# A change to a kernel

A Trainium2 kernel in raw Bass. Each change is traced through the code before it is run; then its result is given, and at the end why.

## The inputs

From the reference program:

~~~python
kernel_name = 'mk_xattn_seq_d1_seqx_r2_432b35'
~~~

The reference program's inputs, by name, type and shape:

~~~text
x: float32 [16, 256, 512]
ctx_1024: float32 [16, 256, 512]
fside_BxSx2_0: float32 [16, 256, 2]
fside_BxS2x2_0: float32 [16, 256, 2]
mask_BxS2_bf1: bool [16, 256]
L0_xattn_q_norm_g: float32 [512]
L0_xattn_q_norm_b: float32 [512]
L0_xattn_kv_norm_g: float32 [512]
L0_xattn_kv_norm_b: float32 [512]
L0_xattn_in_proj_w: float32 [1536, 512]
L0_xattn_in_proj_b: float32 [1536]
L0_xattn_out_proj_w: float32 [512, 512]
L0_xattn_out_proj_b: float32 [512]
L0_xattn_spatial_scale: float32 [16]
L0_xattn_spatial_offset: float32 [16]
L0_xattn_mlp_norm_g: float32 [512]
L0_xattn_mlp_norm_b: float32 [512]
L0_xattn_mlp_w1: float32 [2048, 512]
L0_xattn_mlp_b1: float32 [2048]
L0_xattn_mlp_w2: float32 [512, 2048]
L0_xattn_mlp_b2: float32 [512]
~~~

## The kernel

This version passes the check below. Parts that the changes do not touch are left out, as marked.

~~~python
import itertools
from contextlib import ExitStack
import concourse.bass as bass
from concourse import mybir
F32 = mybir.dt.float32
F16 = mybir.dt.float16
BF16 = mybir.dt.bfloat16
U8 = mybir.dt.uint8
ALU = mybir.AluOpType
ACT = mybir.ActivationFunctionType
AX = mybir.AxisListType
P = 128
# ... lines 13 to 23 left out
        self.engine, self.reached = engine, {}
    def wait_ge(self, sem, value):
        if value > self.reached.get(id(sem), 0):
            self.reached[id(sem)] = value
            self.engine.wait_ge(sem, value)
def due(slot, first, every, count):
    k, rest = divmod(slot - first, every)
    return (k,) if rest == 0 and 0 <= k < count else ()
def build_block(nc, x, ctx, tok_xy, q_xy, mask, w_qkv, w_o, w_1, w_2, cols, b_o, b_2, sp_scale, sp_offset, out, w2_dram):
    B, L, D = x.shape
    T = ctx.shape[1]
    H = sp_scale.shape[1]
    HD = D // H
    FF = w_1.shape[1]
    KT = D // P
    LC, TC = L // P, T // P
    HG, HPG = H // 4, 4
    MT = FF // P
# ... lines 42 to 47 left out
    with es:
        ARENA, ARENA_END = 16512, 229344
        at, top = {}, [ARENA]
        def sb(name, shape, dt, off=None):
            size = mybir.dt.size(dt)
            for n in shape[1:]:
                size *= n
            if off is None:
                off = top[0]
                top[0] += (size + 31) // 32 * 32
                assert top[0] <= ARENA_END, (name, top[0])
            at[name] = off
            return nc.alloc_sbuf_tensor_at(name, shape, dt, offset=off)
        SOFT_RING, NAT_RING, PT_RING, STACK_RING, DIST_RING, X1_RING, U_RING, HID_RING, W2_RING = 6, 4, 6, 2, 2, 6, 2, 2, 3
        CH, XT_RING, C_STAGES = 4, 3, 3
        cols_sb = sb("cols", [P, cols.shape[1]], F32)
# ... lines 64 to 71 left out
        neg_max = sb("neg_max", [P, SOFT_RING, LC], F32)
        shift = sb("shift", [P, 6], F32)
        row_sum = sb("row_sum", [P, SOFT_RING, LC], F32)
# ... lines 75 to 82 stand in the diff
        norm = sb("norm", [P, 13], F32)
        inv = sb("inv", [P, 13], F32)
        gain = sb("gain", [P, 3, KT], F32)
        gain_1 = sb("gain_1", [P, 4, KT], F32)
        b_scale = sb("b_scale", [P, 2], F32)
        factor = sb("factor", [P, 5], F32)
        up_scale = sb("up_scale", [P, 4], F32)
        w_2_scale = sb("w_2_scale", [P, 4], F32)
# ... lines 91 to 97 stand in the diff
        b_o_sb = sb("b_o", [P, D], F32)
        b_2_sb = sb("b_2", [P, D], F32)
        w_sec = [sb(f"w_{n}", [P, 2, KT, D], F16) for n in "qkvo"]
        w_1_sb = sb("w_1", [P, 2, KT, FF], F16)
        w_2_sb = sb("w_2", [P, W2_RING, 2, D], F16)
        raw = sb("raw", [P, 4, D], F32)
        x1_n = sb("x1_n", [P, D], F32)
        x_nat = sb("x_nat", [P, 2, 2, D], F16)
# ... lines 106 to 111 left out
        v_parts = sb("v_parts", [P, 2, TC, 2, D], F16)
        pT_whole = sb("pT_whole", [P, PT_RING, TC, L], F32, at["pT"])
        v_whole = sb("v_whole", [P, 2, TC, D], F32, at["v_parts"])
        dist = sb("dist", [P, DIST_RING, LC, T], F32)
        attnT = sb("attnT", [P, 2, 2, HG, L], F16)
        x1 = sb("x1", [P, X1_RING, D], F32)
        h_nat = sb("h_nat", [P, 2, 2, D], F16)
        tok_rows = sb("tok_rows", [P, 2, T], F32, at["h_nat"])
        hT = sb("hT", [P, 2, 2, 2 * KT, P], F16)
        u = sb("u", [P, U_RING, CH, L], F32)
# ... lines 122 to 129 stand in the diff
        row_q = sb("row_q", [P, P], F32, at["h_nat"] + 2 * D * 2)
        rows_1 = sb("rows_1", [P, D], F32, at["x1"] + (KT + 1) * D * 4)
        bias_v = sb("bias_v", [P, KT, P], F32, at["x1"] + KT * D * 4)
        mask_u8 = sb("mask_u8", [B, T], U8, at["x1"] + (KT + 1) * D * 4)
        cols_sq = sb("cols_sq", [P, cols.shape[1]], F32, at["x1"] + (KT + 1) * D * 4 + T)
        mask_row = sb("mask_row", [B, T], F16, at["x1"] + (KT + 1) * D * 4 + 2 * T)
        def bank(name):
            return es.enter_context(nc.psum_tensor(name, [P, 512], F32))
# ... lines 138 to 141 left out
        ps_up = [bank("ps_up0"), bank("ps_up1")]
        ps_down = [bank("ps_down0"), bank("ps_down1")]
        def sem(name):
            return es.enter_context(nc.semaphore(name))
        def sems(name, count):
            return [sem(f"{name}{i}") for i in range(count)]
        DMA = 16
        G_Q, B_Q, G_KV, B_KV, B_IN, G_M, B_M, B_1 = 0, 4, 8, 12, 16, 28, 32, 36
        SEC_Q, SEC_K, SEC_V, SEC_O = range(4)
        ITEM, GROUP, BATCH = 1, HPG, H
        W1, W2 = range(2)
        N_CHUNKS = MT // CH
# ... lines 154 to 163 left out
        N_STEPS = B * MT
        FIRST_SLOT, LAST_SLOT = -32, DOWN + N_STEPS + 4
        s_cols, s_small, s_bo, s_b2, s_mask, s_id = [sem(n) for n in ("s_cols", "s_small", "s_bo", "s_b2", "s_mask", "s_id")]
        s_raw, s_st, s_ag, s_ve, s_rs, s_ap = sems("s_raw", 4), sem("s_st"), sem("s_ag"), sem("s_ve"), sem("s_rs"), sem("s_ap")
        s_xhi, s_xlo, s_xt = sem("s_xhi"), sem("s_xlo"), sems("s_xt", 4)
        s_qk, s_qkhi, s_qklo, s_stack = sem("s_qk"), sem("s_qkhi"), sem("s_qklo"), sems("s_stack", STACK_RING)
        s_v, s_vhi, s_vlo = sem("s_v"), sem("s_vhi"), sem("s_vlo")
        s_xy, s_sq, s_d2, s_dist, s_mrow = sem("s_xy"), sem("s_sq"), sem("s_d2"), sem("s_dist"), sem("s_mrow")
        s_bias, s_score, s_max, s_exp, s_one, s_inv, s_phi, s_plo = [
            sem(n) for n in ("s_bias", "s_score", "s_max", "s_exp", "s_one", "s_inv", "s_phi", "s_plo")]
        s_pnorm, s_turn, s_whole = sem("s_pnorm"), sem("s_turn"), sem("s_whole")
        s_pt, s_pv, s_ahi, s_alo = sems("s_pt", PT_RING), sem("s_pv"), sem("s_ahi"), sem("s_alo")
        s_res, s_xbo, s_o, s_x1, s_xb2 = sems("s_res", X1_RING), sem("s_xbo"), sem("s_o"), sem("s_x1"), sem("s_xb2")
        s_hst, s_hag, s_hve, s_hrs, s_hap = [sem(n) for n in ("s_hst", "s_hag", "s_hve", "s_hrs", "s_hap")]
        s_hhi, s_hlo, s_ht = sem("s_hhi"), sem("s_hlo"), sems("s_ht", 2)
        s_m1, s_u, s_gelu, s_hidhi, s_hidlo, s_m2, s_out = [
# ... lines 180 to 187 stand in the diff
        s_gram, s_spread, s_top = sem("s_gram"), sem("s_spread"), sem("s_top")
# ... lines 189 to 202 stand in the diff
        def p_unit(G):
            return 1.0 if G < FIRST_HG else 1.0 / P_SCALE
        def n_hi(w, k):
# ... lines 206 to 212 left out
        def n_qk(G, which):
            return 2 * G + which + 1
        def n_stack(G):
# ... lines 216 to 222 stand in the diff
            return (s_vhi, n_half(b, tt)) if b < 2 else (s_vlo, n_half(b, tt) - FIRST_TILES)
        vo_uses = []
        for slot in range(FIRST_SLOT, LAST_SLOT):
# ... lines 226 to 236 left out
        x_rows = x.rearrange("b (c p) d -> (b c) p d", p=P)
        c_rows = ctx.rearrange("b (c p) d -> (b c) p d", p=P)
        out_rows = out.rearrange("b (c p) d -> (b c) p d", p=P)
# ... lines 240 to 249 stand in the diff
        mask_kept = stack[97:97 + B, 0, 0, 0, :]
        def row_of(sec):
            return row_q if sec == SEC_Q else row_kv
# ... lines 253 to 260 left out
        def at_tile(slot, steady, *early):
            for b, slots in enumerate(early):
                yield from ((b, n) for n in range(4) if slot == slots[n])
            for n in range(4):
                for b in due(slot, steady[n] + BATCH * len(early), BATCH, B - len(early)):
                    yield b + len(early), n
        def at_pair(slot, steady, *early):
            for b, slots in enumerate(early):
                yield from ((b, which) for which in range(2) if slot == slots[which])
            for which in range(2):
                for b in due(slot, steady[which] + BATCH * len(early), BATCH, B - len(early)):
                    yield b + len(early), which
# ... lines 273 to 285 left out
        def qk_bias(G, which):
            sec = SEC_Q if which else SEC_K
            return bias_qkv[:, sec * KT + G % HG:sec * KT + G % HG + 1]
        def w_src(sec):
            src = w_o if sec == SEC_O else w_qkv[:, sec * D:(sec + 1) * D]
            return src.rearrange("(k p) n -> p k n", p=P)
        def c_half(n, half_of):
            if n < N_CHUNKS:
                rows = w_1[2 * half_of * P:(2 * half_of + 2) * P, n * D:(n + 1) * D]
            else:
                m = KT * (n - N_CHUNKS) + 2 * half_of
                rows = w_2[m * P:(m + 2) * P, :]
# ... lines 298 to 305 stand in the diff
            return w_2_sb[:, s % W2_RING, :, :].bitcast(F32).rearrange("p w n -> p (w n)")
        def sync_program(engine):
            e, gate = engine, Gate(engine)
# ... lines 309 to 311 left out
            def load_coordinates(b):
                gate.wait_ge(s_sq, 4 * b)
                gate.wait_ge(s_ht[0], DMA * (b - 2))
                e.dma_start(tok_rows[:], tok_xy[b:b + 1].to_broadcast([P, 2, T])).then_inc(s_xy, DMA)
# ... lines 316 to 345 left out
            def h_turn(b, tt):
                gate.wait_ge(s_hlo, n_half(b, tt))
                gate.wait_ge(s_m1, MT * (b - 1))
                gate.wait_ge(s_wlo, n_piece(2 * N_CHUNKS - 3, KT - 1))
# ... lines 350 to 356 stand in the diff
                gate.wait_ge(s_store[ring], DMA * (t // X1_RING))
                e.dma_start(x1[:, ring, :], x_rows[t]).then_inc(s_res[ring], DMA)
            def load_w2(s):
                ring = s % W2_RING
                gate.wait_ge(s_w2st[ring], DMA * ((MT - 1 - ring) // W2_RING + 1))
                gate.wait_ge(s_m2, s - W2_RING + 1)
                e.dma_start(w2_stage(s), w2_dram[s % MT]).then_inc(s_w2[ring], DMA)
            def store_out(t):
                gate.wait_ge(s_out, t + 1)
                e.dma_start(out_rows[t], x1[:, t % X1_RING, :]).then_inc(s_store[t % X1_RING], DMA)
            def load_weight(sec):
                e.dma_start(w_stage[sec][:], w_src(sec)).then_inc(s_w[sec - SEC_V], DMA)
            def load_quarters(sec):
                for k in range(KT):
                    e.dma_start(w_stage[sec][:, k, :], w_src(sec)[:, k, :]).then_inc((s_wk if sec == SEC_K else s_wq)[k], DMA)
            def load_chunk(n, half_of):
                if n >= C_STAGES:
                    gate.wait_ge(s_wlo, n_piece(n - C_STAGES, 2 * half_of + 1))
                    gate.wait_ge(s_brow, 3 + min(n - C_STAGES + 1, N_CHUNKS))
                dst = c_stage[n % C_STAGES][:, 2 * half_of:2 * half_of + 2, :]
                e.dma_start(dst, c_half(n, half_of)).then_inc(s_wc[n % C_STAGES][half_of], DMA)
            def store_w2(s):
                gate.wait_ge(s_wlo, n_piece(N_CHUNKS, s))
                e.dma_start(w2_dram[s], w2_stage(s)).then_inc(s_w2st[s % W2_RING], DMA)
            def load_small():
                e.dma_start(scale_neg[:], sp_scale.to_broadcast([P, H])).then_inc(s_small, DMA)
                e.dma_start(offset_sb[:], sp_offset.to_broadcast([P, H])).then_inc(s_small, DMA)
# ... lines 384 to 386 left out
            def load_out_bias():
                e.dma_start(b_o_sb[:], b_o.to_broadcast([P, D])).then_inc(s_bo, DMA)
            def load_mlp_bias():
                e.dma_start(b_2_sb[:], b_2.to_broadcast([P, D])).then_inc(s_b2, DMA)
# ... lines 391 to 436 left out
        def tensor_program(engine):
            e, gate = engine, Gate(engine)
            def weight_bias(sec):
                gate.wait_ge(s_cols, DMA)
                b_ln = B_Q if sec == SEC_Q else B_KV
                if sec == SEC_V:
                    gate.wait_ge(s_row, ROW_Q)
                for k in range(KT):
                    if sec == SEC_V:
                        gate.wait_ge(s_w[0], DMA)
                    else:
                        gate.wait_ge((s_wk if sec == SEC_K else s_wq)[k], DMA)
                    for q in range(KT):
                        mm = e.matmul(ps_bias[sec][32 * q:32 * q + 1, 0:P], cols_sb[:, b_ln + k:b_ln + k + 1], w_stage[sec][:, k, q * P:(q + 1) * P],
                                      start=(k == 0), stop=(k == KT - 1))
                mm.then_inc(s_brow)
            def turn_bias(sec):
                gate.wait_ge(s_row, AT[sec] + 1)
                gate.wait_ge(s_id, ID_EYE)
                e.transpose(bias_turned(ps_bias[sec], 1), row_of(sec)[0:ROWS, :], ident[0:ROWS, 0:ROWS]).then_inc(s_bturn)
            def turn_bias_1():
                gate.wait_ge(s_row, ROW_1)
                for c in range(N_CHUNKS):
                    mm = e.transpose(bias_turned(ps_bias_1, c), rows_1[0:ROWS, c * P:(c + 1) * P], ident[0:ROWS, 0:ROWS])
                mm.then_inc(s_bturn)
            def w1_bias(c, k):
                gate.wait_ge(s_wc[c % C_STAGES][k // 2], n_staged(c))
                for q in range(KT):
                    mm = e.matmul(ps_bias_1[32 * q:32 * q + 1, c * P:(c + 1) * P], cols_sb[:, B_M + k:B_M + k + 1], staged(c, k)[:, q * P:(q + 1) * P],
                                  start=(k == 0), stop=(k == KT - 1))
                if k == KT - 1:
                    mm.then_inc(s_brow)
            def value_bias_out():
                gate.wait_ge(s_bcol, BIAS_V)
                gate.wait_ge(s_w[1], DMA)
                for k in range(KT):
                    mm = e.matmul(ps_pv[:], bias_v[:, k, :], w_stage[SEC_O][:, k, :], start=(k == 0), stop=(k == KT - 1))
                mm.then_inc(s_brow_o)
            def column_totals():
                gate.wait_ge(s_colsum, 1)
                gate.wait_ge(s_id, ID_ONES)
# ... lines 478 to 520 stand in the diff
                    b, hg = divmod(G, HG)
                    for which, sec in ((0, SEC_K), (1, SEC_Q)):
                        for tt in range(LC):
                            gate.wait_ge(s_xt[2 * which + tt], DMA * (b + 1))
                        gate.wait_ge(s_qklo, n_qk(G, which) - 1)
                        gate.wait_ge(s_wlo, AT[sec] + 1)
                        for k in range(KT):
                            for wp, xp in PASSES:
                                last = (k, wp, xp) == (KT - 1,) + PASSES[-1]
                                mm = e.matmul(ps_qk[:, which * L:(which + 1) * L], w_sec[sec][:, wp, k, hg * P:(hg + 1) * P],
                                              xT_of(b, which)[:, :, xp * KT + k, :], start=(k, wp, xp) == (0, 0, 0), stop=last)
                                if last:
                                    mm.then_inc(s_qk)
                                yield
            def vo_project():
                for use in vo_uses:
                    kind, b, tt = use
                    if kind == "v":
                        gate.wait_ge(s_xt[tt], DMA * (b + 1))
                        gate.wait_ge(s_wlo, AT[SEC_V] + 1)
                    else:
                        gate.wait_ge(s_alo, 4 * b + 4)
                        gate.wait_ge(s_wlo, AT[SEC_O] + 1)
                    gate.wait_ge(*vo_empty(use))
                    for k in range(KT):
                        for xp, wp in PASSES:
                            first, last = (k, xp, wp) == (0, 0, 0), (k, xp, wp) == (KT - 1,) + PASSES[-1]
                            if kind == "v":
                                mm = e.matmul(ps_vo[:], xT_of(b, 0)[:, tt, xp * KT + k, :],
                                              w_sec[SEC_V][:, wp, k, :], start=first, stop=last)
                            else:
                                mm = e.matmul(ps_vo[:], attnT[:, b % 2, xp, k, tt * P:(tt + 1) * P],
                                              w_sec[SEC_O][:, wp, k, :], start=first, stop=last)
                            if last:
                                mm.then_inc(s_v if kind == "v" else s_o)
                            yield
            def scores(i):
# ... lines 558 to 561 left out
                for lc in range(LC):
                    mm = e.matmul(ps_s[:, lc * T:(lc + 1) * T], stack[0:97, ring, j, query, lc * P:(lc + 1) * P],
                                  stack[0:97, ring, j, 1 - query, :], start=True, stop=True)
                mm.then_inc(s_score)
            def turn(i):
# ... lines 567 to 570 left out
                for tc in range(TC):
                    for lc in range(LC):
                        at_col = tc * L + lc * P
                        mm = e.transpose(ps_down[i % 2][:, at_col:at_col + P], soft[:, ring, lc, tc * P:(tc + 1) * P], ident[:])
                mm.then_inc(s_turn)
            def attend_whole(G):
# ... lines 577 to 581 left out
                for tc in range(TC):
                    for j in range(HPG):
                        h = hg * HPG + j
                        mm = e.matmul(ps_pv[32 * j:32 * j + 32, 0:L], v_whole[:, b, tc, h * HD:(h + 1) * HD],
                                      pT_whole[:, (4 * G + j) % PT_RING, tc, :], start=(tc == 0), stop=(tc == TC - 1))
                mm.then_inc(s_pv)
            def attend(G):
# ... lines 589 to 594 left out
                for n, (tc, pp, vp) in enumerate(rounds):
                    for j in range(HPG):
                        h = hg * HPG + j
                        mm = e.matmul(ps_pv[32 * j:32 * j + 32, 0:L], v_parts[:, b % 2, tc, vp, h * HD:(h + 1) * HD],
                                      pT[:, (4 * G + j) % PT_RING, pp * LC * TC + tc:(pp + 1) * LC * TC:TC, :],
                                      start=(n == 0), stop=(n == len(rounds) - 1))
                mm.then_inc(s_pv)
            def mlp_up(s):
                b, m = divmod(s, MT)
                for tt in range(LC):
                    gate.wait_ge(s_ht[tt], DMA * (b + 1))
                gate.wait_ge(s_wlo, n_piece(N_CHUNKS - 1, KT - 1))
                gate.wait_ge(s_u, s - 1)
                gate.wait_ge(s_n2, N_W)
                gate.wait_ge(s_bcol, BIAS_1)
                for k in range(KT):
                    for wp, xp in PASSES:
                        mm = e.matmul(ps_up[s % 2][:, 0:L], w_1_sb[:, wp, k, m * P:(m + 1) * P], hT[:, b % 2, :, xp * KT + k, :],
                                      start=(k, wp, xp) == (0, 0, 0), stop=(k, wp, xp) == (KT - 1,) + PASSES[-1])
                mm.then_inc(s_m1)
            def mlp_down(s):
                b, m = divmod(s, MT)
                chunk, i = divmod(s, CH)
# ... lines 618 to 624 stand in the diff
                    for hp, wp in PASSES:
                        mm = e.matmul(ps_down[tt][:], hid[:, chunk % HID_RING, i, hp, tt * P:(tt + 1) * P], w_2_sb[:, s % W2_RING, wp, :],
                                      start=(m == 0 and (hp, wp) == PASSES[0]), stop=(m == MT - 1 and (hp, wp) == PASSES[-1]))
                mm.then_inc(s_m2)
            def clear_rows():
                e.matmul(ps_bias_1[:], w_sec[SEC_K][:, HI, 0, 0:P], w_sec[SEC_K][:, HI, 0, :], start=True, stop=True)
# ... lines 631 to 634 left out
            def keep_busy(bank, count):
                gate.wait_ge(s_wlo, AT[SEC_K] + 1)
                for _ in range(count):
                    e.matmul(bank[:], w_sec[SEC_K][:, HI, 0, 0:P], w_sec[SEC_K][:, HI, 0, :], start=True, stop=True)
            STEPS = KT * len(PASSES)
            SLOT_STEPS = 14
            VO_FILL = 6
            qk, vo, vo_ready = qk_project(), vo_project(), 0
            for slot in range(FIRST_SLOT, LAST_SLOT + 1):
# ... lines 644 to 646 left out
                for at_slot, count in ((-30, 1), (-28, 1), (-8, 8), (-6, 6)):
                    if slot == at_slot:
# ... lines 649 to 651 left out
                for i in due(slot, 3, ITEM, FIRST):
                    turn(i)
                for sec, at_slot in ((SEC_K, -31), (SEC_Q, -29), (SEC_V, -3)):
                    if slot == at_slot:
# ... lines 656 to 660 left out
                for s in due(slot, UP, ITEM, N_STEPS):
                    mlp_up(s)
                for which in range(2):
                    for G in due(slot, QK_PROJ + 2 * which, GROUP, N_HG):
                        for _ in range(STEPS):
                            next(qk)
# ... lines 667 to 673 stand in the diff
                if slot == -6:
                    turn_bias(SEC_Q)
                if slot == 1:
# ... lines 677 to 686 stand in the diff
                    vo_ready += STEPS * len(due(slot, V_PROJ[tt], BATCH, B))
                    vo_ready += STEPS * len(due(slot, O_PROJ[tt], BATCH, B))
                vo_done = min(VO_FILL, vo_ready)
                for _ in range(vo_done):
                    next(vo)
                vo_ready -= vo_done
                for G in due(slot, 8, GROUP, FIRST_HG):
                    attend_whole(G)
                for G in due(slot, 9 + GROUP * FIRST_HG, GROUP, N_HG - FIRST_HG):
                    attend(FIRST_HG + G)
                for i in due(slot, UP, ITEM, N_ITEMS - 1 - UP):
# ... lines 698 to 704 stand in the diff
                    keep_busy(ps_down[slot % 2], max(0, SLOT_STEPS - taken))
                for s in due(slot, DOWN, ITEM, N_STEPS):
                    mlp_down(s)
        def scalar_program(engine):
            e, gate = engine, Gate(engine)
# ... lines 710 to 727 stand in the diff
                    gate.wait_ge(s_bturn, ROW_K)
                e.activation(row_of(sec)[0:ROWS, :], bias_rows(ps_bias[sec]), ACT.Copy).then_inc(s_row)
            def bias_rows_1():
                gate.wait_ge(s_brow, 3 + N_CHUNKS)
                gate.wait_ge(s_mkept, DMA)
                gate.wait_ge(s_colsum, 1)
                e.activation(rows_1[0:ROWS, :], ps_bias_1[0:ROWS, :], ACT.Copy).then_inc(s_row)
            def weight_hi(sec, pieces):
                gate.wait_ge(s_gs, GAINED_Q if sec == SEC_Q else GS[AT[sec]])
                for k in pieces:
                    scale = factor[:, 2:3] if sec == SEC_O else gain[:, sec, k:k + 1]
                    e.activation(w_sec[sec][:, HI, k, :], w_stage[sec][:, k, :], ACT.Copy, scale=scale).then_inc(s_whi)
            def w1_hi(c, k):
                gate.wait_ge(s_gs, GS[AT_W1 + c])
                gate.wait_ge(s_wlo, 2)
                gate.wait_ge(s_brow, 2)
                e.activation(w_1_sb[:, HI, k, c * D:(c + 1) * D], staged(c, k), ACT.Copy, scale=gain_1[:, c, k:k + 1]).then_inc(s_whi)
            def w2_hi(s):
                c, m = divmod(s, CH)
                gate.wait_ge(s_gs, GS[AT_W2 + c])
                gate.wait_ge(s_w2st[s % W2_RING], DMA * (s // W2_RING))
                e.activation(w_2_sb[:, s % W2_RING, HI, :], staged(N_CHUNKS + c, m), ACT.Copy, scale=w_2_scale[:, c:c + 1]).then_inc(s_whi)
# ... lines 750 to 765 left out
            def exps(i):
# ... lines 767 to 769 left out
                for lc in range(LC):
                    gate.wait_ge(s_max, 2 * i + lc + 1)
                    e.activation(soft[:, ring, lc, :], soft[:, ring, lc, :], ACT.Exp, scale=-1.0, bias=neg_max[:, ring, lc:lc + 1],
                                 accum_out=row_sum[:, ring, lc:lc + 1]).then_inc(s_exp)
# ... lines 774 to 801 left out
            def up_out(s):
# ... lines 803 to 808 left out
                e.activation(u[:, chunk % U_RING, i, :], ps_up[s % 2][:, 0:L], ACT.Identity, scale=up_scale[:, chunk % N_CHUNKS:chunk % N_CHUNKS + 1],
                             bias=bias_1[:, s % MT:s % MT + 1]).then_inc(s_u)
            def mlp_gelu(chunk):
                gate.wait_ge(s_u, CH * (chunk + 1))
                tile = u[:, chunk % U_RING, :, :]
                e.activation(tile, tile, ACT.Gelu).then_inc(s_gelu)
            for slot in range(FIRST_SLOT, LAST_SLOT + 1):
# ... lines 816 to 828 left out
                for i in due(slot, 0, ITEM, N_ITEMS):
# ... lines 830 to 837 left out
                for s in due(slot, UP, ITEM, N_STEPS):
# ... lines 839 to 842 left out
                for sec, at_slot in ((SEC_K, -24), (SEC_Q, -24), (SEC_V, 0)):
                    if slot == at_slot:
                        bias_row(sec)
                if slot == 17:
                    bias_rows_1()
                for sec, at_slot in ((SEC_K, -25), (SEC_Q, -20), (SEC_V, -3)):
                    if slot == at_slot:
# ... lines 850 to 863 stand in the diff
                    for b in after_first(slot, -1 + c, 7 + c):
                        dist_square(b, c)
                for step in due(slot, 2, ITEM, MT):
                    w1_hi(*divmod(step, KT))
                for s in due(slot, 18, ITEM, MT):
                    w2_hi(s)
                for chunk in due(slot, UP + CH - 1, CH, B * N_CHUNKS):
# ... lines 871 to 873 left out
        def vector_program(engine):
            e, gate = engine, Gate(engine)
            def column_sums():
                gate.wait_ge(s_colsq, 1)
                e.tensor_reduce(sums[:, 0:13], cols_sq[:].rearrange("p (s k) -> p s k", k=KT), AX.X, ALU.add).then_inc(s_colsum)
            def mix_columns():
                gate.wait_ge(s_tot, 1)
                for n, (g, shift) in enumerate(((2, 3), (0, 1), (7, 8))):
                    e.scalar_tensor_tensor(out=mix[:, n:n + 1], in0=ps_tot[:, shift:shift + 1], scalar=1.0 / D, in1=sums[:, g:g + 1],
                                           op0=ALU.mult, op1=ALU.add).then_inc(s_mix)
# ... lines 884 to 898 stand in the diff
                if w in BIASED:
                    bias = {AT[s]: s for s in (SEC_K, SEC_Q, SEC_V)}.get(w, 5 + w - AT_W1)
                    gate.wait_ge(s_mix, 4)
                    e.tensor_scalar(mine, square, bias_d[:, bias:bias + 1], TINY, ALU.add, ALU.max).then_inc(s_n2)
                else:
                    e.tensor_scalar(mine, square, TINY, None, ALU.max).then_inc(s_n2)
            def gains(w):
                gate.wait_ge(s_pow, w + 1)
# ... lines 907 to 909 left out
                if w < AT[SEC_O]:
                    sec = {AT[s]: s for s in (SEC_K, SEC_Q, SEC_V)}[w]
                    g = G_Q if sec == SEC_Q else G_KV
                    e.tensor_scalar(gain[:, sec, :], cols_sb[:, g:g + KT], my_inv, W_SCALE, ALU.mult, ALU.mult).then_inc(s_gs)
                    if sec != SEC_V:
                        e.tensor_scalar(b_scale[:, sec:sec + 1], my_inv, A_SCALE, None, ALU.mult).then_inc(s_gs)
                elif w == AT[SEC_O]:
                    e.tensor_scalar(factor[:, 2:3], my_inv, W_SCALE_WIDE, None, ALU.mult).then_inc(s_gs)
                    e.scalar_tensor_tensor(out=factor[:, 3:4], in0=mine, scalar=1.0 / (A_SCALE * W_SCALE_WIDE),
                                           in1=norm[:, AT[SEC_V]:AT[SEC_V] + 1], op0=ALU.mult, op1=ALU.mult).then_inc(s_gs)
                elif w < AT_W2:
                    c = w - AT_W1
                    e.tensor_scalar(gain_1[:, c, :], cols_sb[:, G_M:G_M + KT], my_inv, W_SCALE_WIDE, ALU.mult, ALU.mult).then_inc(s_gs)
                    if c == N_CHUNKS - 1:
                        e.tensor_scalar(up_scale[:], norm[:, AT_W1:AT_W2], 1.0 / (H_SCALE * W_SCALE_WIDE), None, ALU.mult).then_inc(s_gs)
                else:
                    c = w - AT_W2
                    e.tensor_scalar(w_2_scale[:, c:c + 1], my_inv, W_SCALE_WIDE, None, ALU.mult).then_inc(s_gs)
            def score_factors():
                key, query = slice(AT[SEC_K], AT[SEC_K] + 1), slice(AT[SEC_Q], AT[SEC_Q] + 1)
                e.scalar_tensor_tensor(out=factor[:, 0:1], in0=norm[:, query], scalar=-SCORE_SCALE / A_SCALE ** 2,
                                       in1=norm[:, key], op0=ALU.mult, op1=ALU.mult).then_inc(s_gs)
                e.scalar_tensor_tensor(out=factor[:, 1:2], in0=inv[:, query], scalar=A_SCALE ** 2 / SCORE_SCALE,
                                       in1=inv[:, key], op0=ALU.mult, op1=ALU.mult).then_inc(s_gs)
            def hidden_norm():
                e.tensor_tensor(hid_norm[:, 0, :], norm[:, AT_W2:N_W], norm[:, AT_W1:AT_W2], ALU.mult).then_inc(s_n2)
                gate.wait_ge(s_n2, N_W + 1)
                e.tensor_tensor(hid_norm[:, 1, :], hid_norm[:, 0, :], hid_norm[:, 0, :], ALU.mult).then_inc(s_n2)
                gate.wait_ge(s_n2, N_W + 2)
                e.tensor_reduce(norm2[:, N_W:N_W + 1], hid_norm[:, 1, :], AX.X, ALU.add).then_inc(s_n2)
                gate.wait_ge(s_n2, N_W + 3)
                e.tensor_scalar(norm2[:, N_W:N_W + 1], norm2[:, N_W:N_W + 1], TINY, None, ALU.max).then_inc(s_n2)
            def hidden_scales():
                gate.wait_ge(s_pow, N_W + 1)
                e.reciprocal(inv[:, N_W:N_W + 1], norm[:, N_W:N_W + 1]).then_inc(s_invw)
                gate.wait_ge(s_invw, N_W + 1)
                e.tensor_scalar(hid_scale[:], norm[:, AT_W2:N_W], inv[:, N_W:N_W + 1], A_SCALE, ALU.mult, ALU.mult).then_inc(s_gs)
                e.tensor_scalar(factor[:, 4:5], norm[:, N_W:N_W + 1], 1.0 / (A_SCALE * W_SCALE_WIDE), None, ALU.mult).then_inc(s_gs)
            def small_negate():
                gate.wait_ge(s_small, 3 * DMA)
                e.tensor_scalar(q_neg[:], q_neg[:], -1.0, None, ALU.mult).then_inc(s_cst)
            def small_scale():
                gate.wait_ge(s_gs, GS[AT[SEC_Q]])
                e.tensor_scalar(scale_neg[:], scale_neg[:], factor[:, 1:2], -1.0, ALU.mult, ALU.mult).then_inc(s_cst)
                e.tensor_scalar(offset_sb[:], offset_sb[:], factor[:, 1:2], None, ALU.mult).then_inc(s_cst)
            def bias_column(sec):
                part = slice(sec * KT, (sec + 1) * KT)
                gate.wait_ge(s_bturn, AT[sec] + 1)
                e.tensor_tensor(bias_qkv[:, part], bias_columns(ps_bias[sec], 1), cols_sb[:, B_IN + sec * KT:B_IN + (sec + 1) * KT], ALU.add).then_inc(s_bcol)
                gate.wait_ge(s_bcol, 2 * AT[sec] + 1)
                gate.wait_ge(s_gs, GAINED_Q if sec == SEC_Q else GS[AT[sec]])
# ... lines 961 to 967 stand in the diff
                gate.wait_ge(s_tv, 1)
                e.tensor_copy(bias_v[:], bias_qkv[:, part].rearrange("p (k o) -> p k o", o=1).to_broadcast([P, KT, P])).then_inc(s_bcol)
            def bias_out():
# ... lines 971 to 973 left out
            def bias1_columns():
                gate.wait_ge(s_bturn, ROW_1)
                turned = ps_bias_1[:].rearrange("p (m r) -> p m r", m=MT)[:, :, 0]
                e.tensor_tensor(bias_1[:], turned, cols_sb[:, B_1:B_1 + MT], ALU.add).then_inc(s_bcol)
            def weight_lo(sec, pieces):
                for k in pieces:
                    gate.wait_ge(s_whi, n_hi(AT[sec], k))
                    scale = factor[:, 2:3] if sec == SEC_O else gain[:, sec, k:k + 1]
                    sub = e.scalar_tensor_tensor(out=w_sec[sec][:, LO, k, :], in0=w_stage[sec][:, k, :], scalar=scale,
# ... lines 983 to 985 left out
            def w1_lo(c, k):
                gate.wait_ge(s_whi, n_hi(AT_W1 + c, k))
# ... lines 988 to 990 left out
                e.scalar_tensor_tensor(out=w_1_sb[:, LO, k, c * D:(c + 1) * D], in0=staged(c, k), scalar=gain_1[:, c, k:k + 1],
                                       in1=w_1_sb[:, HI, k, c * D:(c + 1) * D], op0=ALU.mult, op1=ALU.subtract).then_inc(s_wlo)
            def w2_lo(s):
                c, m = divmod(s, CH)
                gate.wait_ge(s_whi, n_hi(AT_W2, s))
# ... lines 996 to 1060 left out
            def add_residual(b, tt):
# ... lines 1062 to 1065 left out
                gate.wait_ge(s_gs, GS[AT[SEC_O]])
                e.scalar_tensor_tensor(out=tile, in0=ps_vo[:], scalar=factor[:, 3:4], in1=tile, op0=ALU.mult, op1=ALU.add).then_inc(s_x1)
            def h_stats(b, tt):
# ... lines 1069 to 1071 left out
                e.bn_stats(stats[:, 4 + tt, :], x1[:, t % X1_RING, :]).then_inc(s_hst)
# ... lines 1073 to 1079 left out
            def hid_lo(chunk):
                gate.wait_ge(s_hidhi, chunk + 1)
                e.scalar_tensor_tensor(out=hid[:, chunk % HID_RING, :, LO, :], in0=u[:, chunk % U_RING, :, :], scalar=hid_scale[:, chunk % N_CHUNKS:chunk % N_CHUNKS + 1],
                                       in1=hid[:, chunk % HID_RING, :, HI, :], op0=ALU.mult, op1=ALU.subtract).then_inc(s_hidlo)
            def mlp_out(t):
                tile = x1[:, t % X1_RING, :]
                gate.wait_ge(s_m2, MT * (t // 2 + 1))
                gate.wait_ge(s_xb2, t + 1)
                e.scalar_tensor_tensor(out=tile, in0=ps_down[t % 2][:], scalar=factor[:, 4:5], in1=tile, op0=ALU.mult, op1=ALU.add).then_inc(s_out)
            for slot in range(FIRST_SLOT, LAST_SLOT + 1):
                if slot == -31:
                    column_sums()
                for i in due(slot, 0, ITEM, N_ITEMS):
# ... lines 1093 to 1112 stand in the diff
                        gains(w)
                if slot == 31:
                    hidden_norm()
# ... lines 1116 to 1119 left out
                if slot == -21:
                    bias_column(SEC_K)
                if slot == -5:
                    bias_column(SEC_Q)
# ... lines 1124 to 1176 left out
        def gpsimd_program(engine):
            e, gate = engine, Gate(engine)
            def norm_root(w):
                gate.wait_ge(s_n2, w + 1 if w < N_W else N_W + 4)
                gate.wait_ge(s_id, ID_HALF)
                e.tensor_tensor(norm[:, w:w + 1], norm2[:, w:w + 1], half[:, 0, 0:1], ALU.pow).then_inc(s_pow)
# ... lines 1183 to 1195 left out
            def h_apply(b, tt):
# ... lines 1197 to 1200 left out
                e.tensor_scalar(x1_n[:], x1[:, t % X1_RING, :], shift[:, 4 + tt:5 + tt], rstd[:, 4 + tt:5 + tt], ALU.add, ALU.mult).then_inc(s_hap)
# ... lines 1202 to 1206 left out
                    gate.wait_ge(s_xt[n - 2], DMA * (b + 1))
                e.tensor_scalar(x_nat[:, n % 2, HI, :], raw[:, n, :], 1.0, 1.0, ALU.mult, ALU.mult).then_inc(s_xhi)
            def h_hi(b, tt):
# ... lines 1210 to 1216 stand in the diff
                d = dist[:, b % DIST_RING, :, :]
                e.tensor_tensor(d, d, sq[:], ALU.add).then_inc(s_d2)
            def p_normalise(i):
# ... lines 1220 to 1232 left out
            def bias_tile(i):
# ... lines 1234 to 1237 left out
                gate.wait_ge(s_cst, 3)
                e.tensor_scalar(soft[:, i % SOFT_RING, :, :], dist[:, b % DIST_RING, :, :], scale_neg[:, h:h + 1], offset_sb[:, h:h + 1],
                                ALU.mult, ALU.add).then_inc(s_bias)
            def hid_hi(chunk):
                gate.wait_ge(s_gelu, chunk + 1)
                gate.wait_ge(s_m2, CH * (chunk - HID_RING + 1))
                gate.wait_ge(s_gs, GS_ALL)
                gate.wait_ge(s_wlo, n_piece(2 * N_CHUNKS - 1, KT - 1))
# ... lines 1246 to 1308 left out
        block = es.enter_context(nc.Block())
# ... lines 1310 to 1314 left out
def kernel(**inputs):
# ... lines 1316 to 1320 left out
    B, L, D = x.shape
# ... lines 1322 to 1346 left out
    x1 = nc.dram_tensor("x1_scratch", (B * L // P, P, D), F32).ap()
    build_block(nc, *aps, out, x1)
    return run_bass_kernel_spmd(nc, [arrays], core_ids=[0]).results[0]["out_0"]
~~~

## The check

Each version is built for the chip and then run in the instruction-level simulator with its race detector on. The run must end, and the outputs must be finite and agree with the reference within bounds. A version can fail by a data race, a semaphore race, a deadlock, NaN or inf, wrong values, a read of memory that it has not written, or a refusal by the build. The simulator fills memory that was never written with NaN and refuses most reads of bytes that still belong to an earlier tile. The race detector takes semaphore waits and drains, with what follows from them, as order. Queue order serves between TensorE's matmuls and transposes, except in the row-tile case below; on another engine it does not order a compute instruction's write after an earlier compute instruction's read, whatever the distance. It also counts as data races, when nothing orders them, two engines on one PSUM bank and 32-partition quadrant, reads included; two matmuls from different row tiles of one tiling mode into one bank and quadrant; and two Pool instructions in which different Q7 cores both read or both write the same 16 partitions, the cores being counted from each operand's start partition. A wait on an engine's compute instruction covers its earlier compute instructions. Most reads of SBUF or PSUM bytes last written under another tensor's name are refused, padding included.

## Change 1, to the kernel above

~~~diff
--- before.py
+++ after.py
@@ -75,8 +75,7 @@
         row_one = sb("row_one", [P, SOFT_RING, LC], F32)
         row_inv = sb("row_inv", [P, SOFT_RING, LC], F32)
         sums = sb("sums", [P, 17], F32)
-        ssq = sb("ssq", [P, 8], F32)
-        w_ssq = sb("w_ssq", [P, 2, KT], F32)
+        ssq = sb("ssq", [P, 12], F32)
         mix = sb("mix", [P, 3], F32)
         bias_d = sb("bias_d", [P, 9], F32)
         norm2 = sb("norm2", [P, 13], F32)
@@ -91,7 +90,7 @@
         hid_norm = sb("hid_norm", [P, 2, 4], F32)
         hid_scale = sb("hid_scale", [P, 4], F32)
         one = sb("one", [P, 1], F32)
-        mix_top = sb("mix_top", [P, 1], F32)
+        mix_top = sb("mix_top", [P, 3], F32)
         ident = sb("ident", [P, P], F32)
         bias_qkv = sb("bias_qkv", [P, 3 * KT], F32)
         bias_1 = sb("bias_1", [P, MT], F32)
@@ -122,8 +121,7 @@
         hid = sb("hid", [P, HID_RING, CH, 2, L], F16)
         w_stage = [sb(f"w_stage{i}", [P, KT, D], F32, at["w_1"] + i * KT * D * 4) for i in range(4)]
         c_stage = [sb(f"c_stage{i}", [P, KT, D], F32, off) for i, off in enumerate((at["u"], at["hid"], at["hT"]))]
-        square_out = sb("square_out", [P, KT * D], F32, at["x1"])
-        diag_out = sb("diag_out", [P, P], F32, at["h_nat"] + 2 * D * 2)
+        diag_out = sb("diag_out", [P, P], F32)
         mask_f32 = sb("mask_f32", [B, T], F32, at["x1"] + (KT + 1) * D * 4 + 4 * T)
         sq = sb("sq", [P, LC, T], F32, at["x1_n"])
         row_kv = sb("row_kv", [P, P], F32, at["x1"] + KT * D * 4)
@@ -180,8 +178,8 @@
             sem(n) for n in ("s_m1", "s_u", "s_gelu", "s_hidhi", "s_hidlo", "s_m2", "s_out")]
         s_w2, s_store = sems("s_w2_", W2_RING), sems("s_store", X1_RING)
         s_w, s_wk, s_wq, s_wc = sems("s_w", 2), sems("s_wk", KT), sems("s_wq", KT), [sems(f"s_wc{i}_", 2) for i in range(C_STAGES)]
-        s_colsq, s_colsum, s_wsq, s_tot, s_mix, s_n2, s_pow, s_gs, s_cst = [
-            sem(n) for n in ("s_colsq", "s_colsum", "s_wsq", "s_tot", "s_mix", "s_n2", "s_pow", "s_gs", "s_cst")]
+        s_colsq, s_colsum, s_tot, s_mix, s_n2, s_pow, s_gs, s_cst = [
+            sem(n) for n in ("s_colsq", "s_colsum", "s_tot", "s_mix", "s_n2", "s_pow", "s_gs", "s_cst")]
         s_whi, s_wlo, s_w2st, s_invw, s_wh = sem("s_whi"), sem("s_wlo"), sems("s_w2st", W2_RING), sem("s_invw"), sem("s_wh")
         s_mkept, s_tv, s_brow, s_bcol, s_brow_o, s_bo_all = sem("s_mkept"), sem("s_tv"), sem("s_brow"), sem("s_bcol"), sem("s_brow_o"), sem("s_bo_all")
         s_row, s_bturn = sem("s_row"), sem("s_bturn")
@@ -189,14 +187,15 @@
         ID_ONES, ID_HALF, ID_FILL, ID_STACK, ID_EYE = 1, 3, 4, 6, 8
         AT = {SEC_K: 0, SEC_Q: 1, SEC_V: 2, SEC_O: 3}
         N_W, AT_W1, AT_W2 = 12, 4, 8
-        WSQ = (KT, 2 * KT, 2 * KT + 1, 2 * KT + 2)
         BIAS_K, BIAS_Q, BIAS_V, BIAS_1 = 2, 4, 5, 6
         GS = list(itertools.accumulate((2, 4, 1, 2) + (1, 1, 1, 2) + (1, 1, 1, 1)))
         GS_ALL = GS[-1] + 2
         GAINED_Q = GS[0] + 2
-        TOTAL = (-30, -28, -4, -2) + tuple(range(0, 32, 4))
-        NORM = (-28, -25, -3, -1) + tuple(range(1, 33, 4))
-        GAIN = (-27, -24, -3, 0) + tuple(range(2, 34, 4))
+        GRAM = (-31, -29, -6, -2, -2) + tuple(range(2, 28, 4))
+        DIAGONAL = (-29, -26, -6, -1, -1) + tuple(range(3, 29, 4))
+        TOTAL = (-30, -28, -4, -1, -1) + tuple(range(4, 32, 4))
+        NORM = (-28, -25, -3, 0, 0) + tuple(range(5, 33, 4))
+        GAIN = (-27, -24, -3, 1, 1) + tuple(range(6, 34, 4))
         ROW_K, ROW_Q, ROW_V, ROW_1 = 1, 2, 3, 4
         def n_piece(n, k):
             return 4 + KT * n + k + 1
@@ -216,7 +215,6 @@
             return DMA * (HPG * (G // STACK_RING + 1) + G // HG + 1)
         def n_pt(i):
             return DMA * (i // PT_RING - (FIRST - 1 - i % PT_RING) // PT_RING)
-        GRAM = -2
         QK_PROJ = -7
         V_PROJ, O_PROJ, H_APPLY = (0, 4), (23, 25), (25, 27)
         def v_ready(b, tt):
@@ -240,10 +238,11 @@
         ps_bias = {SEC_K: ps_down[0], SEC_Q: ps_down[1], SEC_V: ps_pv}
         ROWS = 32 * (KT - 1) + 1
         ps_bias_1, ps_tot = ps_up[1], ps_up[0]
-        MIX = {0: 0, 1: 1, 2: 0}
+        MIX = {0: 0, 1: 1, 2: 0, 4: 2, 5: 2, 6: 2, 7: 2}
         BIASED = (0, 1, 2, 4, 5, 6, 7)
-        gram_of = ps_tot[:, P:2 * P]
-        spread_of = ps_tot[:, 2 * P:3 * P]
+        spread_of = ps_up[1][:, 0:3 * P]
+        def gram_of(w):
+            return (ps_up[1] if w == AT[SEC_O] else ps_tot)[:, P:2 * P]
         def of_tensor(w):
             return slice(13 + w, 14 + w)
         fill = attnT[:, 0, HI, 0:2, :]
@@ -298,8 +297,11 @@
             return rows.rearrange("(k p) n -> p k n", p=P)
         def staged(n, k):
             return c_stage[n % C_STAGES][:, k, :]
-        def upper_halves(n, k):
-            return staged(n, k).bitcast(BF16).rearrange("p (n two) -> p n two", two=2)[:, :, 1]
+        def whole_of(w, k):
+            sec = {AT[s]: s for s in range(4)}.get(w)
+            return staged(w - AT_W1, k) if sec is None else w_stage[sec][:, k, :]
+        def upper_halves(w, k):
+            return whole_of(w, k).bitcast(BF16).rearrange("p (n two) -> p n two", two=2)[:, :, 1]
         def n_staged(n):
             return DMA * (n // C_STAGES + 1)
         def w2_stage(s):
@@ -350,7 +352,6 @@
                 e.dma_start_transpose(hT[:, b % 2, tt, :, :], h_nat[:, tt, :, :].rearrange("p w d -> p (w d)")).then_inc(s_ht[tt], DMA)
             def load_residual(t):
                 ring = t % X1_RING
-                gate.wait_ge(s_wsq, WSQ[3])
                 gate.wait_ge(s_brow_o, 1)
                 if t >= KT:
                     gate.wait_ge(s_bturn, ROW_1)
@@ -478,43 +479,38 @@
                 e.matmul(ps_tot[:, 0:13], one[:].to_broadcast([P, P]), sums[:, 0:13], start=True, stop=True).then_inc(s_tot)
             def total(w):
                 gate.wait_ge(s_mix, 4)
-                if w >= 2:
-                    gate.wait_ge(s_top, 1)
-                gate.wait_ge(s_n2, w)
-                if AT_W1 <= w < AT_W2:
-                    gate.wait_ge(s_top, 1)
-                    factors = mix_top[:].to_broadcast([P, P])
-                else:
-                    factors = (mix[:, MIX[w]:MIX[w] + 1] if w in MIX else one[:]).to_broadcast([P, P])
-                if w in (AT[SEC_V], AT[SEC_O]):
-                    gate.wait_ge(s_wsq, WSQ[w])
-                    squares = sums[:, of_tensor(w)]
-                elif w < AT_W1:
-                    gate.wait_ge(s_wsq, WSQ[w])
-                    squares = w_ssq[:, w, :]
-                else:
-                    gate.wait_ge(s_wh, w - AT_W1 + 1)
-                    squares = ssq[:, w - AT_W1:w - AT_W1 + 1]
-                parts = squares.shape[-1]
-                for k in range(parts):
-                    mm = e.matmul(ps_tot[:, of_tensor(w)], factors, squares[:, k:k + 1], start=(k == 0), stop=(k == parts - 1))
-                mm.then_inc(s_tot)
+                gate.wait_ge(s_top, 1)
+                gate.wait_ge(s_n2, AT[SEC_O] if w == AT_W1 else w)
+                gate.wait_ge(s_wh, w + 1 if w != AT[SEC_O] else w + 2)
+                factors = (mix_top[:, MIX[w]:MIX[w] + 1] if w in MIX else one[:]).to_broadcast([P, P])
+                e.matmul(ps_tot[:, of_tensor(w)], factors, ssq[:, w:w + 1], start=True, stop=True).then_inc(s_tot)
             def mix_spread():
                 gate.wait_ge(s_mix, 4)
                 gate.wait_ge(s_id, ID_EYE)
-                gate.wait_ge(s_n2, 2)
-                e.matmul(spread_of, mix[:, 2:3].to_broadcast([P, P]), ident[:], start=True, stop=True).then_inc(s_spread)
-            def gram(n):
-                for half_of in range(2):
-                    gate.wait_ge(s_wc[n % C_STAGES][half_of], n_staged(n))
-                gate.wait_ge(s_top, 1)
-                gate.wait_ge(s_n2, AT_W1 + n)
-                gate.wait_ge(s_wh, n)
+                for n in range(3):
+                    mm = e.matmul(spread_of[:, n * P:(n + 1) * P], mix[:, n:n + 1].to_broadcast([P, P]), ident[:], start=True, stop=True)
+                mm.then_inc(s_spread)
+            def landed(w, k):
+                if w < 2:
+                    gate.wait_ge((s_wk if w == AT[SEC_K] else s_wq)[k], DMA)
+                elif w < AT_W1:
+                    gate.wait_ge(s_w[w - 2], DMA)
+                else:
+                    gate.wait_ge(s_wc[(w - AT_W1) % C_STAGES][k // 2], n_staged(w - AT_W1))
+            def gram(w):
+                if w == AT[SEC_O]:
+                    gate.wait_ge(s_top, 1)
+                elif w == AT_W1:
+                    gate.wait_ge(s_n2, w - 1)
+                else:
+                    gate.wait_ge(s_n2, w)
+                    gate.wait_ge(s_wh, w)
                 for k in range(KT):
-                    rows = upper_halves(n, k)
+                    landed(w, k)
+                    rows = upper_halves(w, k)
                     for q in range(KT):
                         block = rows[:, q * P:(q + 1) * P]
-                        mm = e.matmul(gram_of, block, block, start=(k == 0 and q == 0), stop=(k == KT - 1 and q == KT - 1))
+                        mm = e.matmul(gram_of(w), block, block, start=(k == 0 and q == 0), stop=(k == KT - 1 and q == KT - 1))
                 mm.then_inc(s_gram)
             def qk_project():
                 for G in range(N_HG):
@@ -618,7 +614,7 @@
                 gate.wait_ge(s_hidlo, chunk + 1)
                 gate.wait_ge(s_w2[s % W2_RING], DMA * (s // W2_RING + 1))
                 gate.wait_ge(s_whole, FIRST)
-                gate.wait_ge(s_wh, 2 * N_CHUNKS)
+                gate.wait_ge(s_wh, N_W)
                 for tt in range(LC):
                     if m == 0:
                         gate.wait_ge(s_out, 2 * (b - 1) + tt + 1)
@@ -667,7 +663,7 @@
                 for w in range(N_W):
                     if slot == TOTAL[w]:
                         total(w)
-                if slot == -9:
+                if slot == -32:
                     mix_spread()
                 if slot == -8:
                     turn_bias(SEC_K)
@@ -677,10 +673,9 @@
                     turn_bias(SEC_V)
                 if slot == 18:
                     turn_bias_1()
-                if slot == GRAM + 1:
-                    gram(0)
-                for n in due(slot, GRAM + CH, CH, 2 * N_CHUNKS - 1):
-                    gram(n + 1)
+                for w in range(N_W):
+                    if slot == GRAM[w]:
+                        gram(w)
                 for step in due(slot, 1, ITEM, MT):
                     w1_bias(*divmod(step, CH))
                 for tt in range(2):
@@ -698,7 +693,7 @@
                     scores(UP + 1 + i)
                 if 0 <= slot < DOWN:
                     taken = 1 + (2 if due(slot, 3, ITEM, FIRST) else 0) + (5 if due(slot, 8, GROUP, FIRST_HG) else 0) + (6 if slot % 2 else 0) + (6 if slot >= UP else 0)
-                    taken += vo_done + (1 if due(slot, 1, ITEM, MT) else 0) + (5 if due(slot, GRAM, CH, 2 * N_CHUNKS) else 0)
+                    taken += vo_done + (1 if due(slot, 1, ITEM, MT) else 0) + (5 if slot in GRAM else 0)
                     taken += 16 if slot == 4 else 0
                     gate.wait_ge(s_bcol, BIAS_Q)
                     gate.wait_ge(s_whole, min(slot - 3, FIRST))
@@ -710,18 +705,6 @@
             def columns_square():
                 gate.wait_ge(s_cols, DMA)
                 e.activation(cols_sq[:], cols_sb[:], ACT.Square).then_inc(s_colsq)
-            def quarter_squares(sec):
-                for k in range(KT):
-                    gate.wait_ge((s_wk if sec == SEC_K else s_wq)[k], DMA)
-                    gate.wait_ge(s_wsq, KT * AT[sec] - KT + k + 1)
-                    e.activation(square_out[:, k * D:(k + 1) * D], w_stage[sec][:, k, :], ACT.Square,
-                                 accum_out=w_ssq[:, AT[sec], k:k + 1]).then_inc(s_wsq)
-            def weight_square(sec):
-                w = AT[sec]
-                gate.wait_ge(s_w[sec - SEC_V], DMA)
-                gate.wait_ge(s_wsq, WSQ[w - 1])
-                e.activation(square_out[:], w_stage[sec][:].rearrange("p k n -> p (k n)"), ACT.Square,
-                             accum_out=sums[:, of_tensor(w)]).then_inc(s_wsq)
             def bias_row(sec):
                 gate.wait_ge(s_brow, AT[sec] + 1)
                 if sec == SEC_V:
@@ -850,14 +833,8 @@
                         weight_hi(sec, range(KT))
                 for half_of in due(slot, 1, ITEM, 2):
                     weight_hi(SEC_O, range(2 * half_of, 2 * half_of + 2))
-                for sec, at_slot in ((SEC_K, -31), (SEC_Q, -30)):
-                    if slot == at_slot:
-                        quarter_squares(sec)
                 if slot == -6:
                     dist_sqrt(0)
-                for sec, at_slot in ((SEC_V, -6), (SEC_O, -4)):
-                    if slot == at_slot:
-                        weight_square(sec)
                 for c in range(2):
                     if slot == -22:
                         dist_square(0, c)
@@ -884,15 +861,13 @@
                 e.tensor_scalar(bias_d[:], ps_tot[:, 4:13], 1.0 / D, None, ALU.mult).then_inc(s_mix)
             def mix_largest():
                 gate.wait_ge(s_spread, 1)
-                e.tensor_reduce(mix_top[:], spread_of, AX.X, ALU.max).then_inc(s_top)
-            def diagonal(n):
-                gate.wait_ge(s_gram, n + 1)
-                gate.wait_ge(s_tot, AT_W1 + n + 1)
+                e.tensor_reduce(mix_top[:], spread_of.rearrange("p (n q) -> p n q", n=3), AX.X, ALU.max).then_inc(s_top)
+            def diagonal(w):
+                gate.wait_ge(s_gram, w + 1)
                 gate.wait_ge(s_id, ID_EYE)
-                gate.wait_ge(s_bturn, ROW_Q)
-                gate.wait_ge(s_wh, n)
-                e.scalar_tensor_tensor(out=diag_out[:], in0=gram_of, scalar=1.0, in1=ident[:], op0=ALU.mult, op1=ALU.mult,
-                                       accum_out=ssq[:, n:n + 1]).then_inc(s_wh)
+                gate.wait_ge(s_wh, w)
+                e.scalar_tensor_tensor(out=diag_out[:], in0=gram_of(w), scalar=1.0, in1=ident[:], op0=ALU.mult, op1=ALU.mult,
+                                       accum_out=ssq[:, w:w + 1]).then_inc(s_wh)
             def square_norm(w):
                 gate.wait_ge(s_tot, w + 2)
                 mine, square = norm2[:, w:w + 1], ps_tot[:, of_tensor(w)]
@@ -961,7 +936,6 @@
                 e.tensor_scalar(bias_qkv[:, part], bias_qkv[:, part], b_scale[:, sec:sec + 1], None, ALU.mult).then_inc(s_bcol)
             def bias_v_spread():
                 gate.wait_ge(s_bturn, ROW_V)
-                gate.wait_ge(s_wsq, WSQ[3])
                 part = slice(SEC_V * KT, (SEC_V + 1) * KT)
                 e.tensor_tensor(bias_qkv[:, part], bias_columns(ps_bias[SEC_V], 1), cols_sb[:, B_IN + SEC_V * KT:B_IN + (SEC_V + 1) * KT],
                                 ALU.add).then_inc(s_tv)
@@ -1093,20 +1067,18 @@
                     score_max(i)
                 for k in due(slot, 2, 2, N_ITEMS // 2):
                     inverse(k)
-                for b, n in at_tile(slot, (-30, -29, -17, -17), (-30, -30, -28, -28), (1, 2, 4, 4), (9, 10, 15, 15)):
+                for b, n in at_tile(slot, (-30, -29, -17, -17), (-30, -30, -28, -27), (1, 2, 4, 4), (9, 10, 15, 15)):
                     norm_stats(b, n)
                     norm_aggregate(b, n)
-                for b, which in at_pair(slot, (-29, -17), (-30, -28), (2, 4), (10, 15)):
+                for b, which in at_pair(slot, (-29, -17), (-30, -27), (2, 4), (10, 15)):
                     norm_eps(b, which)
                 if slot == -30:
                     mix_columns()
-                if slot == -8:
+                if slot == -29:
                     mix_largest()
-                if slot == GRAM + 2:
-                    diagonal(0)
-                for n in due(slot, GRAM + 1 + CH, CH, 2 * N_CHUNKS - 1):
-                    diagonal(n + 1)
                 for w in range(N_W):
+                    if slot == DIAGONAL[w]:
+                        diagonal(w)
                     if slot == NORM[w]:
                         square_norm(w)
                     if slot == GAIN[w]:
@@ -1210,7 +1182,7 @@
                 gate.wait_ge(s_hap, n_half(b, tt))
                 gate.wait_ge(s_ht[tt], DMA * b)
                 if tt == 1:
-                    gate.wait_ge(s_wh, 2 * N_CHUNKS)
+                    gate.wait_ge(s_bturn, ROW_Q)
                 e.tensor_scalar(h_nat[:, tt, HI, :], x1_n[:], 1.0, 1.0, ALU.mult, ALU.mult).then_inc(s_hhi)
             def dist_sum(b):
                 gate.wait_ge(s_sq, 4 * b + 4)
~~~

### Trace

1. Hunks in order.
- `ssq` grows to [P,12]; `w_ssq` goes; `mix_top` becomes [P,3].
- `square_out` goes; `diag_out` gets its own 512 B.
- `s_wsq` and `WSQ` go; new slot tables GRAM, DIAGONAL, TOTAL, NORM, GAIN.
- `MIX` gains 4..7; `spread_of` moves to `ps_up[1][:, 0:384]`; `gram_of(3)` is in `ps_up[1]`, the others in `ps_tot` (`ps_up[0]`).
- `upper_halves(w,k)` now covers `w_stage`.
- `load_residual` and `bias_v_spread` lose `s_wsq` waits.
- `total`, `mix_spread`, `gram` rewritten; `mlp_down` waits `s_wh` 12; `mix_spread` at slot -32.
- ScalarE square functions removed.
- `mix_largest` (slot -29) and `diagonal(w)` rewritten; `norm_stats` slot -28 becomes -27.
- `h_hi` waits `s_bturn` ROW_Q instead of `s_wh`.

2. Space. Added: 512 (`diag_out`) + 32 (`ssq` 32 to 64 padded); removed 32 (`w_ssq`); `mix_top` stays at 32. Net +512 B. The total cannot be formed with lines left out.

3. Deadlock at the start? TensorE slot -32: `mix_spread` waits `s_mix` 4, given by VectorE `mix_columns` at slot -30, which waits `s_tot` 1 from `column_totals`. The call of `column_totals` is left out; `mix_spread` stands late in the loop body. If it were called at -31, TensorE would block for ever. FIRST_SLOT is -32 and lines 644 to 646 open the loop body; the call slot is not printed, so this is open. VectorE before -30: `column_sums` at -31 and `norm_stats` at -30 need ScalarE and DMA only, as far as printed.

4. First trips. TensorE body order: `weight_bias`, `total`, `mix_spread`, `turn_bias`, `gram`. VectorE order per w: `diagonal`, `square_norm`, `gains`.
- TE -31: `gram(0)` waits `s_n2` 0, `s_wh` 0, then `s_wk[k]`. It writes bank `ps_up[0]` columns 128:256.
- Does this meet VectorE's reads of `ps_tot` in `mix_columns`? `mix_spread` at -32 waited `s_mix` 4, and the fourth increment is the `bias_d` read of `ps_tot[:, 4:13]`. Closed by that wait.
- VE -29: `mix_largest` waits `s_spread` 1; `diagonal(0)` waits `s_gram` 1, gives `s_wh` 1.
- TE -30: `total(0)` waits `s_top` 1, `s_wh` 1; gives `s_tot` 2. VE -29 needs nothing later than TE -31.
- TE -29: `gram(1)` waits `s_n2` 1, from `square_norm(0)` at VE -28, which waits `s_tot` 2. It follows the read of bank 0.
- VE -26 `diagonal(1)`, `s_wh` 2; TE -28 `total(1)` waits for it. VectorE work at -28 to -26 includes `norm_stats` and `gains(0)`, whose waits are partly left out. ScalarE `weight_hi(K)` at -25 waits `s_gs` 2 from `gains(0)` at -27, unchanged.
- VE -25 `square_norm(1)` waits `s_tot` 3. No cycle in the printed waits.

5. `ps_up[1]` early. The call in the loop at -30 and -28 and the slot of `clear_rows` are left out. `keep_busy` waits `s_wlo` 1, from `weight_lo(K)`, which needs `gains(0)`, which needs `total(0)`. At slot -30 that loop stands before `total`, so a `keep_busy` call there would hang; TOTAL[0] was -30 before too, so those lines (649 to 651) cannot be that plain call. Every TensorE write after `total(0)` follows `s_top` 1, so `mix_largest`'s read is covered from -30 on. At -31 the printed writes go to `ps_down[0]` and `ps_up[0]`.

6. V, O and the first W1 chunk.
- TE -6 `gram(2)`: `s_n2` 2, `s_wh` 2, `s_w[0]`. VE -6 `diagonal(2)`, `s_wh` 3. TE -4 `total(2)`: `s_n2` 2, `s_wh` 3. VE -3 `square_norm(2)`, `s_n2` 3.
- TE -2 `gram(3)` into `ps_up[1]` after `s_top` 1; `gram(4)` into bank 0 waits `s_n2` 3, which follows `diagonal(2)` on VectorE. It needs `s_wc[0]`.
- VE -1 `diagonal(3)`, `diagonal(4)`: `s_gram` 4, 5; `s_wh` 4, 5.
- TE -1 `total(3)` waits `s_wh` 5, so bank 0's read by `diagonal(4)` is over; `total(4)` waits `s_n2` 3 and `s_wh` 5.
- Does `square_norm(3)` read bank 0 while `total(4)` writes it? It begins with `gate.wait_ge(s_tot, w + 2)`. Increments: `column_totals` 1, `total(0)` 2, (1) 3, (2) 4, (3) 5, (4) 6. For w=3 the wait is 5: only `total(3)`.
- `total(4)` waits `gate.wait_ge(s_n2, AT[SEC_O] if w == AT_W1 else w)`, that is 3, the increment of `square_norm(2)`, not 4. So `total(4)` writes `ps_tot[:, 17]` on all 128 partitions right after `total(3)`, and VE slot 0 reads `ps_tot[:, 16]` released by `s_tot` 5.
- Could an earlier VectorE wait cover `total(4)`? Between `diagonal(4)` at -1 and `square_norm(3)` at 0 stand `score_max(0)`, which opens VE slot 0 and reads `ps_s` after `scores(0)`, and parts left out. `scores` printed is for items from UP+1; the slot of `scores(0)` on TensorE is in left-out lines. `score_max(i)` for item 0 at VE slot 0 must wait `s_score` 1. If `scores(0)` is issued at the end of TE slot -1 or in slot 0, it follows `total(4)` and covers it. The printed call `scores(UP + 1 + i)` at slot UP+i issues each item one slot ahead; the early items' call sits at lines 649 to 651, ahead of `total` in the body. One slot ahead there puts `scores(0)` at -1 before `total(4)`; on time puts it at 0, after. The printed lines give no order.
- The Trainium skill, "PSUM — Partial Sum Buffer", says two engines on one bank and quadrant collide even on disjoint columns.

7. Steady trips. `gram(5)` TE 2 waits `s_n2` 5, `s_wh` 5; `diagonal(5)` VE 3; `total(5)` TE 4; `square_norm(5)` VE 5 waits `s_tot` 7. Last: `gram(11)` 26, `diagonal` 27, `total` 28, norm 29; `s_wh` ends at 12 = N_W. `range(2,28,4)` gives 7 entries, total 12. Each bank-0 access follows the previous one.

8. `w1_bias` from TE slot 1 writes `ps_up[1]`; `total(3)` waited `s_wh` 5, covering `diagonal(3)`. `gram(3)`'s `start` clears bits before any `w1_bias` group opens. Columns 0:512 on 97 rows read by `bias_rows_1`: filled by `clear_rows`, slot unprinted.

9. Removed waits. `w_stage` aliases `w_1`; its new readers `gram(0..3)` precede `gains(4)`, which `w1_hi` waits through `s_gs`. `square_out` over `x1` is gone, so the dropped `s_wsq` waits guarded nothing left. `row_q` in `h_nat` is now covered by `s_bturn` ROW_Q. `diagonal` rewrites `diag_out` after `s_wh` w. `ssq[:, w]` is written before `total(w)`. `mix_top` replaces per-row factors with maxima; the norm enters as scale and inverse scale, which cancel.

10. Weighing. The change tailors the waits of w=3 and 4 with care, and `square_norm(3)` is placed at slot 0 just after `score_max(0)`. The printed early `scores` position at the top of the body, against `UP + 1` at the bottom, fits item i at slot i: the bottom call continues with item UP+1 at slot UP, which is consistent only if the top call issued items 0..UP at slots 0..UP. A one-ahead top call would have issued UP+1 twice or ended earlier. So `scores(0)` most likely falls at slot 0, after `total(4)`, and `score_max(0)`'s wait on `s_score` closes the bank conflict. That is the riskiest access; the open items are steps 3 and 2. A pass is the forecast, with a race second.

Verdict before the run: it passes the check (chance of passing: 62 in 100).

### Result

The version failed with a data race.

~~~text
PsumBankConflict: PSUM bank conflict (core 0): DVE READ(ps_up0) and the earlier PE WRITE(ps_up0) both use PSUM bank 4, partitions 0-31, and nothing orders them: the earlier instruction is PE instruction #215 and engine DVE is only synchronized with PE instructions through #214.
Prior Instruction I-11943 :  PE Matmult out=[dt.float32@ps_up0_set+17:[[512, 128], [1, 1]]] in=[dt.float32@ssq_64_set+4:[[12, 128], [1, 1]], dt.float32@mix_top_79_set+2:[[3, 128], [0, 128]]] start_tensor_calc=True stop_tensor_calc=True tile_size=(128, 128) tile_position=(0, 0)  update:S[s_tot]++1
Current Instruction I-5269 : DVE TensorScalarPtr wait:S[s_tot]>=5 out=[dt.float32@norm2_67_set+3:[[13, 128], [1, 1]]] in=[dt.float32@ps_up0_set+16:[[512, 128], [1, 1]], 0.00000000000000000001] op0=AluOpType.max reverse0=False op1=AluOpType.bypass reverse1=False apply_transpose=False is_tensor_scalar_addr=False is_scalar_tensor_tensor=False is_tensor_tensor_scan=False negate_second_output=False  update:S[s_n2]++1
~~~

## Trying a fix

Step 6 raised this fault: `square_norm(3)`, released by `s_tot` 5, reads column 16 of `ps_up0` while `total(4)`, PE #215, writes column 17. Its read must wait for `s_tot` 6. Making `total(4)` wait for `s_n2` 4 instead could block TensorE ahead of `scores(0)`.

~~~diff
--- before.py
+++ after.py
@@ -870,5 +870,5 @@
                                        accum_out=ssq[:, w:w + 1]).then_inc(s_wh)
             def square_norm(w):
-                gate.wait_ge(s_tot, w + 2)
+                gate.wait_ge(s_tot, w + 3 if w == AT[SEC_O] else w + 2)
                 mine, square = norm2[:, w:w + 1], ps_tot[:, of_tensor(w)]
                 if w in BIASED:
~~~

Count 6 comes from `total(4)`, so both reads at slot 0 follow both writes, and `gram(5)` waits for `s_n2` 5 before it writes the bank again. `total(4)` needs only `s_n2` 3 and `s_wh` 5, both given by VectorE before slot 0, so no cycle arises. No space or count changes. What remains is a hidden second fault, such as `clear_rows`, whose slot is not printed, meeting `diagonal(3)` in `ps_up[1]`; a pass is likelier. Chance of passing: 84 in 100.

The patched version passed the check.

The pass confirms that waiting for 6 orders the read after both writes. The patch cures the fault; it was not run on a chip. It gives up the overlap of `square_norm(3)` with `total(4)`. "`total(4)` needs only `s_n2` 3 and `s_wh` 5" omits `s_mix` 4 and `s_top` 1. Restoring `s_n2` 4 in `total(4)` is another place; that it could block ahead of `scores(0)` rests on left-out lines.

## Why change 1 failed

The rule comes from the check and from the Trainium skill, "PSUM — Partial Sum Buffer": two engines on one bank and quadrant collide even on disjoint columns. Before the change, `gate.wait_ge(s_n2, w)` held `total(4)` until `square_norm(3)` had finished. A chip would be harmed whenever the two overlap: by that page, a collision error and possibly wrong data in the read (not run).

The trace in hindsight. Step 6 found the exact pair and counted it correctly. Its search for a covering wait ended with "The printed lines give no order." Step 10 then overturned this with a guess: "So `scores(0)` most likely falls at slot 0, after `total(4)`, and `score_max(0)`'s wait on `s_score` closes the bank conflict." Neither that wait nor the early `scores` call is printed.

The inference was also miscounted. The printed call issues `scores(UP + 1 + i)` at slot UP+i, one slot ahead. An earlier call of items 0..UP at slots -1..UP-1 continues into it with no duplicate, so "consistent only if the top call issued items 0..UP at slots 0..UP" and "would have issued UP+1 twice" are false. That reading may put `scores(0)` before `total(4)`. The message shows that no wait covered the pair, and the patched version passed with this one wait raised.

The printed code showed a wait lowered from `s_n2` 4 to 3 with nothing added in `square_norm`. That was reason enough to rate a race above a pass.

To carry over. When a change lowers the wait of a TensorE write so that two matmuls into one PSUM bank run back to back, recount the wait of each VectorE or ScalarE reader of that bank. Each such read must be ordered with each of the writes in its quadrants, even on other columns: it waits for the write, or the write waits for it. Do not count an unordered pair found in the printed lines as closed on a guess about lines that are left out.
